# A change to a kernel

A Trainium2 kernel in Tile for eight cores. Each change is traced through the code before it is run; then its result is given, and at the end why.

## The inputs

From the reference program:

~~~python
kernel_name = 'mk_audio_tower_d1_tok_aud1d512_r4_cd9c0c'
~~~

The reference program's inputs, by name, type and shape, before any split over the cores:

~~~text
x: bfloat16 [4, 20000]
L0_tok_W: bfloat16 [48, 128]
L0_tok_b: bfloat16 [128]
L0_tok_effective_scale: bfloat16 [1]
L0_attn_q_real: bfloat16 [128]
L0_attn_q_imag: bfloat16 [128]
L0_attn_k_real: bfloat16 [128]
L0_attn_k_imag: bfloat16 [128]
L0_attn_v_real: bfloat16 [128]
L0_attn_v_imag: bfloat16 [128]
L0_ffn_W_router: bfloat16 [128, 8]
L0_ffn_W1: bfloat16 [8, 128, 512]
L0_ffn_b1: bfloat16 [8, 512]
L0_ffn_W2: bfloat16 [8, 512, 128]
L0_ffn_b2: bfloat16 [8, 128]
~~~

## The kernel

This version passes the check below.

~~~python
import re
import numpy as np
import ml_dtypes
import concourse.bass as bass
from concourse import mybir
F32 = mybir.dt.float32
BF16 = mybir.dt.bfloat16
ALU = mybir.AluOpType
ACT = mybir.ActivationFunctionType
AX = mybir.AxisListType
P = 104
HALF = 416
NK = 832
D = 128
E = 8
EPS = 1e-5
ORDER = """
qc S00 S01 mx00 V0 S11 S10 vc0 mx01 V1 S21 hc0 W1 mx11 S20 vc1 mc0 mx10 hc1 NT0 vc2 nc0a mx21 hc2 T01 mc1 hc3
mx20 T00 ex01 W1 ex00 NT1 mc2 S30 nc1a NT2 S31 nc2a mx30 PV0 mx31 T10 T11 rec0 ex10 mc3 W1 ac0 T20 bs0 ex11
x2_0 T21 ex20 NT3 W1 ag0 PV1 ln0 ex21 W1 sd0 rec1 rs0 XP0 ac1 nc3a PV2 xc0v bs1 x2_1 lg0 F00 ra0 F01 ag1 rb0
rl00a rec2 T30 rc0 T31 ln1 ac2 rd0 F02 sd1 re0 rl01a G00 x2_2 bs2 XP1 rf0 rl02a xc1v F03 rg0 cb0 rs1 G01 ag2
st00 ex31 lg1 F04 rl03a ra1 G02 st01 ex30 rb1 F10 rl04a rc1 G03 st02 PV3 ln2 rd1 st03 F05 rl10a re1 G04 rec3
F11 rl05a rf1 ac3 cb1 rg1 sd2 ctp0 G10 rl11a st04 x2_3 F06 bs3 XP2 G05 ctc0 st10 rl06a F07 xc2v ag3 lg2 rs2
st05 G11 rl07a F12 ra2 G06 rb2 st11 ln3 F13 rl12a rc2 bp0 st06 G07 rd2 rl13a F14 ba0 G12 re2 sd3 F20 rl14a
st07 rf2 st12 G13 rs3 cb2 rl20a F15 rg2 G14 st13 rl15a F16 XP3 G20 st14 rl16a F21 xc3v ctp1 G15 st20 rl21a F22
lg3 ctc1 G16 st15 rl22a F17 ra3 G21 rb3 st16 F23 rl17a rc3 bp1 G22 st21 rl23a F24 ba1 G17 st22 rd3 F30 rl24a
re3 G23 st17 F25 rl30a rf3 G24 st23 cb3 F31 rl25a rg3 G30 st24 F26 rl31a G25 st30 F32 rl26a ctp2 G31 st25
rl32a F27 ctc2 G26 st31 F33 rl27a bp2 G32 st26 rl33a F34 ba2 G27 st32 F35 rl34a G33 st27 F36 rl35a G34 st33
F37 rl36a st34 ctp3 G35 rl37a W1 G36 ctc3 st35 bp3 G37 st36 ba3 st37
"""
def input_shard_spec():
    return {"x": (("core_a", "core_b"), None)}
def _consts():
    n = np.arange(128)
    th = 2 * np.pi * (np.outer(n, n) % 128) / 128
    c = np.cos(th) / np.sqrt(128)
    s = np.sin(th) / np.sqrt(128)
    return np.concatenate([c, s], axis=1).astype(ml_dtypes.bfloat16)
I32 = mybir.dt.int32
def bc(ap, n):
    return bass.AP(ap.tensor, ap.offset, [*ap.ap, [0, n]])
def bc_mid(ap, n):
    a = list(ap.ap)
    return bass.AP(ap.tensor, ap.offset, [a[0], [0, n], *a[1:]])
def kernel(tc, ins, outs):
    nc = tc.nc
    v, sc, te, gp = nc.vector, nc.scalar, nc.tensor, nc.gpsimd
    with (
        tc.sbuf_pool(name="w", bufs=1) as w,
        tc.sbuf_pool(name="work", bufs=4) as wk,
        tc.psum_pool(name="ph", bufs=2) as ph,
        tc.psum_pool(name="py", bufs=2) as py,
        tc.psum_pool(name="pa", bufs=4) as pa,
        tc.manual_schedule(),
    ):
        body(tc, nc, v, sc, te, gp, ins, outs[0], w, wk, ph, py, pa)
def body(tc, nc, v, sc, te, gp, ins, out, w, wk, ph, py, pa):
    x = ins["x"]
    fil_src = {nm: ins["L0_attn_" + nm][:].unsqueeze(1) for nm in
               ["q_real", "k_real", "v_real", "q_imag", "k_imag", "v_imag"]}
    sc.preload_act_table_set("exp_and_others")
    wa = w.tile([128, D], BF16, name="wa")
    v.memset(wa[:], 0.0)
    sc.dma_start(out=wa[48:49, :], in_=ins["L0_tok_b"][:].unsqueeze(0))
    ident = w.tile([128, 128], BF16, name="ident")
    gp.memset(ident[:], 0.0)
    gp.affine_select(out=ident[:], in_=ident[:], compare_op=ALU.not_equal, fill=1.0, base=0,
                     pattern=[[-1, 128]], channel_multiplier=1)
    xr = w.tile([P, 2, 120], BF16, name="xr")
    x_ap = x[:, :]
    nc.sync.dma_start(out=xr[:], in_=bass.AP(x_ap.tensor, x_ap.offset, [[96, P], [9984, 2], [1, 120]]))
    nc.sync.dma_start(out=wa[0:48, :], in_=ins["L0_tok_W"][:, :])
    es = w.tile([P, 1], BF16, name="es")
    gp.dma_start(out=es[:], in_=bass.AP(ins["L0_tok_effective_scale"][:].tensor, 0, [[0, P], [1, 1]]))
    cst = w.tile([128, 256], BF16, name="cst")
    cdr = nc.inline_tensor(_consts(), name="consts_k")
    sc.dma_start(out=cst[:], in_=cdr[:, :])
    cm, sm = cst[:, 0:128], cst[:, 128:256]
    filb = w.tile([128, 6], BF16, name="filb")
    for i, nm in enumerate(["q_real", "k_real", "v_real", "q_imag", "k_imag", "v_imag"]):
        eng = (nc.sync, nc.sync, gp, sc, sc, gp)[i]
        eng.dma_start(out=filb[:, i : i + 1], in_=fil_src[nm])
    NPE = 4
    iden7 = w.tile([128, 128], BF16, name="iden7")
    gp.affine_select(out=iden7[:], in_=ident[:], compare_op=ALU.not_equal, fill=-1.0, base=-127,
                     pattern=[[0, 128]], channel_multiplier=1)
    w1r = w.tile([128, NPE, 512], BF16, name="w1r")
    w1 = w.tile([128, E, 512], BF16, name="w1")
    w1l = w.tile([127, E - NPE, 512], BF16, name="w1l")
    w2 = w.tile([128, E, 4, D], BF16, name="w2")
    w1_ap = ins["L0_ffn_W1"][:, :, :]
    for g in range(2):
        es_ = slice(2 * g, 2 * g + 2)
        nc.sync.dma_start(out=w1r[:, es_, :], in_=w1_ap[es_].rearrange("e c h -> c e h"))
    for g in range(2, 4):
        es_ = slice(2 * g, 2 * g + 2)
        nc.sync.dma_start(out=w1[0:127, es_, :], in_=w1_ap[es_, 0:127].rearrange("e c h -> c e h"))
        nc.sync.dma_start(
            out=w1l[:, 2 * g - NPE : 2 * g + 2 - NPE, :],
            in_=bass.AP(w1_ap.tensor, 2 * g * 65536 + 127 * 512, [[0, 127], [65536, 2], [1, 512]]),
        )
    nc.sync.dma_start(out=w1[127:128, :, :], in_=ins["L0_ffn_b1"][:, :].unsqueeze(0))
    for g in range(4):
        es_ = slice(2 * g, 2 * g + 2)
        nc.sync.dma_start(
            out=w2[:, es_], in_=ins["L0_ffn_W2"][:, :, :][es_].rearrange("e (k p) c -> p e k c", p=128)
        )
    wr = w.tile([128, E], BF16, name="wr")
    gp.dma_start(out=wr[:], in_=ins["L0_ffn_W_router"][:, :])
    wrl = w.tile([128, E], BF16, name="wrl")
    wr_ap = ins["L0_ffn_W_router"][:, :]
    gp.dma_start(out=wrl[:], in_=bass.AP(wr_ap.tensor, 127 * E, [[0, 128], [1, E]]))
    b2 = w.tile([128, D], BF16, name="b2")
    gp.memset(b2[:], 0.0)
    gp.dma_start(out=b2[0:E, :], in_=ins["L0_ffn_b2"][:, :])
    fz = w.tile([128, 512], BF16, name="fz")
    v.memset(fz[:], 0.0)
    segT = w.tile([128, NK], BF16, name="segT")
    v.memset(segT[:], 1.0)
    pidv = v.partition_id() % 2
    segS = w.tile([128, 896], BF16, name="segS")
    v.memset(segS[:], 0.0)
    bmat = w.tile([128, 49], BF16, name="bmat")
    v.memset(bmat[:], 0.0)
    wv = w.tile([128, D], BF16, name="wv")
    v.memset(wv[:], 0.0)
    vv = w.tile([128, 7, 132], BF16, name="vv")
    v.memset(vv[:, 0:6, 128:129], 1.0)
    v.memset(vv[:, 6, :], 0.0)
    v.memset(vv[0:64, 6, 128:129], 1.0)
    qt = w.tile([128, HALF], BF16, name="qt")
    x2 = w.tile([P, 4, D], BF16, name="x2")
    zt = w.tile([P, 4, 128], BF16, name="zt")
    cbt = w.tile([P, 4, 128], BF16, name="cbt")
    tie = w.tile([P, E], F32, name="tie")
    epst = w.tile([P, 1], F32, name="epst")
    wt = [None]
    def warm(n, cols=512):
        if wt[0] is None:
            wt[0] = pa.tile([128, 512], F32, name="warm", tag="t")
        for _ in range(n):
            te.matmul(wt[0][:, 0:cols], fz[:, 0:128], fz[:, 0:cols], start=True, stop=True)
    def filler(n):
        f = ph.tile([128, 512], F32, name="fillt", tag="t")
        for _ in range(n):
            te.matmul(f[:], fz[:, 0:128], fz[:], start=True, stop=True)
    warm(4)
    tt = w.tile([P, 6], F32, name="tt")
    sc.activation(tt[:, 0:1], es[:], ACT.Tanh)
    wsum = w.tile([49, 2], F32, name="wsum")
    wmu = w.tile([128, 2], BF16, name="wmu")
    v.memset(wmu[:], 0.0)
    wc = w.tile([49, D], BF16, name="wc")
    for h in range(2):
        ps = ph.tile([48, HALF], BF16, name="pseg", tag="t")
        for j in range(4):
            te.transpose(ps[:, j * P : (j + 1) * P], xr[:, h, 24 * j : 24 * j + 48], ident[0:P, 0:P])
        if h == 0:
            v.tensor_copy(segT[0:48, 0:HALF], ps[:])
        else:
            sc.copy(segT[0:48, HALF:NK], ps[:])
    warm(1, 384)
    v.tensor_reduce(wsum[:, 0:1], wa[0:49, :], AX.X, ALU.add)
    v.tensor_scalar(wsum[:, 1:2], wsum[:, 0:1], 1.0 / D, None, ALU.mult)
    v.tensor_scalar(wc[:], wa[0:49, :], wsum[:, 1:2], None, ALU.subtract)
    v.tensor_tensor(tt[:, 1:2], tt[:, 0:1], tt[:, 0:1], ALU.mult)
    v.tensor_scalar(tt[:, 3:4], tt[:, 0:1], 0.0, 2.0, ALU.is_ge, ALU.mult)
    v.tensor_scalar(tt[:, 1:2], tt[:, 1:2], 1e-30, None, ALU.max)
    v.tensor_scalar(tt[:, 3:4], tt[:, 3:4], 1.0, None, ALU.subtract)
    v.reciprocal(tt[:, 2:3], tt[:, 1:2])
    zp = [ph.tile([P, 4, D], F32, name="zp0", tag="t"), ph.tile([P, 2, D], F32, name="zp1", tag="t"),
          pa.tile([P, 2, D], F32, name="zp2", tag="t")]
    mp = pa.tile([P, 8, 2], F32, name="mp", tag="t")
    st = w.tile([P, 14, 8], F32, name="st")
    SS, U2, MEAN, VAR, EU, Y, A, S_, H, UN, TH, MM, R, RU = (st[:, i, :] for i in range(14))
    gm = w.tile([P, 3, 8], F32, name="gm")
    gown = w.tile([P, 3, 4], F32, name="gown")
    junk = w.tile([P, 6, D], BF16, name="junk")
    pw = py.tile([128, 49], BF16, name="pwt", tag="t")
    def zmm(o, i):
        te.matmul(o, segT[:, i * P : (i + 1) * P], wa[:], start=True, stop=True)
    for i in range(4):
        zmm(zp[0][:, i, :], i)
    for i in (6, 7, 4, 5):
        zmm(zp[1][:, i - 6, :] if i > 5 else zp[2][:, i - 4, :], i)
        if i == 7:
            te.transpose(pw[:], wc[:], ident[0:49, 0:49])
    bn = w.tile([P, 2, 6], F32, name="bn")
    bq = w.tile([P, 2, 2], F32, name="bq")
    for k in range(6):
        sc.activation(junk[:, k, :], zp[0][:, k, :] if k < 4 else zp[2][:, k - 4, :], ACT.Square,
                      accum_out=SS[:, k : k + 1])
    for k in range(2):
        v.bn_stats(bn[:, k, :], zp[1][:, k, :])
    wct = w.tile([128, 49], BF16, name="wct")
    v.tensor_copy(wct[:], pw[:])
    bm = bn[:, :, 1:6:3]
    v.scalar_tensor_tensor(bq[:], bm, 64.0, bm, ALU.mult, ALU.mult)
    v.tensor_copy(wmu[0:49, 0:1], wsum[:, 1:2])
    v.tensor_tensor(bq[:], bq[:], bn[:, :, 2:6:3], ALU.add)
    v.tensor_tensor(wmu[0:49, 1:2], wsum[:, 1:2], wmu[0:49, 0:1], ALU.subtract)
    v.tensor_reduce(SS[:, 6:8], bq[:], AX.X, ALU.add)
    warm(1)
    pcs = py.tile([128, 2, 49], F32, name="pcsw", tag="t")
    te.matmul(pcs[:, 0, :], cm, wct[:], start=True, stop=True)
    te.matmul(pcs[:, 1, :], sm, wct[:], start=True, stop=True)
    for i in range(8):
        te.matmul(mp[:, i, :], segT[:, i * P : (i + 1) * P], wmu[:], start=True, stop=True)
    pidt = te.partition_id() % 2
    t1 = w.tile([128, 2, 49], F32, name="t1")
    t2 = w.tile([128, 2, 49], F32, name="t2")
    sc.copy(t1[:], pcs[:])
    sc.copy(t2[:, 0, :], pcs[:, 1, :])
    sc.mul(t2[:, 1, :], pcs[:, 0, :], -1.0)
    gp.memset(zt[:], 0.0)
    gp.memset(cbt[:], 0.0)
    for e in range(E):
        gp.memset(tie[:, e : e + 1], e * 1e-6)
    gp.memset(epst[:], EPS)
    y = w.tile([128, 2, 3, 49], BF16, name="yfil")
    yt = w.tile([128, 2, 3, 98], F32, name="yt")
    for fs in (slice(0, 2), slice(2, 3)):
        n = fs.stop - fs.start
        for i, t in enumerate((t1, t2)):
            gp.tensor_tensor(yt[:, i, fs], bc_mid(t[:].rearrange("p a b -> p (a b)"), n),
                             bc(filb[:, 3 * i + fs.start : 3 * i + fs.stop], 98), ALU.mult)
        gp.tensor_tensor(
            y[:, :, fs].rearrange("p a f n -> p f a n"), yt[:, 0, fs].rearrange("p f (a n) -> p f a n", a=2),
            yt[:, 1, fs].rearrange("p f (a n) -> p f a n", a=2), ALU.add)
    gp.memset(segS[64:65, :], 1.0)
    wrp = w.tile([128, E], BF16, name="wrp")
    gp.tensor_tensor(wrp[:], wr[:], wrl[:], ALU.subtract)
    for e in range(NPE, E):
        gp.tensor_tensor(w1[0:127, e, :], w1[0:127, e, :], w1l[:, e - NPE, :], ALU.subtract)
    def w1pe(e):
        pc = ph.tile([127, 512], F32, name="pw1", tag="t")
        te.matmul(pc[:], iden7[:, 0:127], w1r[:, e, :], start=True, stop=True)
        sc.copy(w1[0:127, e, :], pc[:])
    w1pe(0)
    w1pe(1)
    warm(3)
    v.tensor_scalar(U2, SS, tt[:, 1:2], 1e-30, ALU.mult, ALU.max)
    v.tensor_reduce(MEAN, mp[:], AX.X, ALU.add)
    v.tensor_scalar(Y.bitcast(I32), U2.bitcast(I32), -0.5, 1597463007.0, ALU.mult, ALU.add)
    v.tensor_scalar(tt[:, 2:3], tt[:, 2:3], EPS, None, ALU.mult)
    v.tensor_tensor(A, Y, U2, ALU.mult)
    v.tensor_tensor(tt[:, 4:5], tt[:, 0:1], tt[:, 3:4], ALU.mult)
    v.tensor_tensor(S_, A, Y, ALU.mult)
    v.tensor_tensor(VAR, MEAN, MEAN, ALU.mult)
    v.tensor_scalar(H, S_, 0.375, -1.25, ALU.mult, ALU.add)
    v.scalar_tensor_tensor(VAR, SS, 1.0 / D, VAR, ALU.mult, ALU.subtract)
    v.tensor_tensor(H, H, S_, ALU.mult)
    v.tensor_scalar(EU, U2, tt[:, 2:3], None, ALU.mult)
    v.scalar_tensor_tensor(UN, H, 1.875, A, ALU.add, ALU.mult)
    sc.activation(TH, UN, ACT.Tanh)
    sc.preload_act_table_set("natural_log_exp_and_others")
    v.memset(qt[:], 0.0)
    v.scalar_tensor_tensor(RU, H, 1.875, Y, ALU.add, ALU.mult)
    ps = py.tile([128, 2, 49], F32, name="ppq", tag="t")
    te.matmul(ps[:], cm, y[:, 0, 0:2, :], start=True, stop=False)
    te.matmul(ps[:], sm, y[:, 1, 0:2, :], start=False, stop=True)
    pqk = w.tile([128, 2, 49], BF16, name="pqk")
    Y2, A2, S2, H2, VM, YM = (w.tile([P, 8], F32, name=f"ch{i}")[:] for i in range(6))
    v.scalar_tensor_tensor(VM, TH, 0.996, VAR, ALU.min, ALU.mult)
    v.tensor_scalar(MM, TH, 0.996, tt[:, 3:4], ALU.min, ALU.mult)
    v.scalar_tensor_tensor(VM, TH, 0.996, VM, ALU.min, ALU.mult)
    G = gm[:, 0, :]
    v.scalar_tensor_tensor(G, RU, tt[:, 4:5], MM, ALU.mult, ALU.mult)
    v.tensor_tensor(VM, VM, EU, ALU.add)
    v.tensor_copy(pqk[:], ps[:])
    warm(1)
    pbm = py.tile([49, 49], F32, name="pb", tag="t")
    te.matmul(pbm[:], pqk[:, 0, :], pqk[:, 1, :], start=True, stop=True)
    v.tensor_tensor(gm[:, 1, :], G, MEAN, ALU.mult)
    v.tensor_scalar(Y2.bitcast(I32), VM.bitcast(I32), -0.5, 1597463007.0, ALU.mult, ALU.add)
    v.tensor_scalar(gm[:, 2, :], gm[:, 1, :], -1.0, None, ALU.mult)
    v.tensor_tensor(A2, Y2, VM, ALU.mult)
    v.tensor_tensor(YM, Y2, MM, ALU.mult)
    v.tensor_tensor(S2, A2, Y2, ALU.mult)
    v.tensor_scalar(bmat[0:49, :], pbm[:], float(1.0 / np.sqrt(128.0)), None, ALU.mult)
    v.tensor_copy(gown[:], gm[:].rearrange("p a (h j) -> p a h j", h=2)[:, :, bass.ds(pidv, 1), :]
                  .rearrange("p a o j -> p a (o j)"))
    v.tensor_scalar(H2, S2, 0.375, -1.25, ALU.mult, ALU.add)
    v.tensor_tensor(H2, H2, S2, ALU.mult)
    v.scalar_tensor_tensor(R, H2, 1.875, YM, ALU.add, ALU.mult)
    pq = py.tile([P, 4, 49], F32, name="pq", tag="t")
    for j in range(4):
        te.matmul(pq[:, j, :], segT[:, bass.ds(pidt * HALF + j * P, P)], bmat[:], start=True, stop=True)
    w1pe(2)
    zown = ph.tile([P, 4, D], F32, name="zown", tag="t")
    for j in range(4):
        te.matmul(zown[:, j, :], segT[:, bass.ds(pidt * HALF + j * P, P)], wa[:], start=True, stop=True)
    w1pe(3)
    pwv = py.tile([49, D], F32, name="pwv", tag="t")
    te.matmul(pwv[:], y[:, 0, 2, :], cm, start=True, stop=False)
    te.matmul(pwv[:], y[:, 1, 2, :], sm, start=False, stop=True)
    sc.copy(wv[0:49, :], pwv[:])
    warm(2)
    hres = w.tile([P, 4, D], F32, name="hres")
    def t_hc(j):
        sc.activation(hres[:, j, :], zown[:, j, :], ACT.Identity, bias=gown[:, 2, j : j + 1],
                      scale=gown[:, 0, j : j + 1])
    ws = w.tile([P, 2, 4, 49], BF16, name="ws")
    qs = w.tile([P, 4, 49], BF16, name="qs")
    xb = xr[:]
    r4 = R.rearrange("p (h j) -> p h j", h=2)
    sc.copy(ws[:, :, :, 48], r4)
    rown = r4[:, bass.ds(pidv, 1), :].rearrange("p o j -> p (o j)")
    v.tensor_tensor(qs[:], pq[:], bc(rown, 49), ALU.mult)
    for h in range(2):
        xwin = bass.AP(xb.tensor, xb.offset + 120 * h, [xb.ap[0], [24, 4], [1, 48]])
        v.tensor_tensor(ws[:, h, :, 0:48], xwin, bc(r4[:, h, :], 48), ALU.mult)
    pqt = pa.tile([49, HALF], BF16, name="pqt", tag="t")
    for j in range(4):
        te.transpose(pqt[:, j * P : (j + 1) * P], qs[:, j, :], ident[0:P, 0:P])
    sc.copy(qt[0:49, 0:P], pqt[:, 0:P])
    for h in range(2):
        ps = pa.tile([49, HALF], BF16, name="pseg2", tag="t")
        for j in range(4):
            te.transpose(ps[:, j * P : (j + 1) * P], ws[:, h, j, :], ident[0:P, 0:P])
        if h == 0:
            v.tensor_copy(segS[0:49, 0:HALF], ps[:])
            v.tensor_copy(segS[0:49, NK:896], ps[:, 0:64])
        else:
            sc.copy(segS[0:49, HALF:NK], ps[:])
    x2T = w.tile([128, 4, P], BF16, name="x2T")
    acc = w.tile([P, 4, D], F32, name="acc")
    CC = w.tile([P, 4, E], F32, name="cc")
    ct = w.tile([128, 4, P], BF16, name="ct")
    rt = w.tile([P, 4, 4, E], F32, name="rt")
    sm_ = w.tile([P, 4, 16], F32, name="small")
    pt, sb = {}, {}
    def t_qc():
        sc.copy(qt[0:49, P:HALF], pqt[:, P:HALF])
    def t_V(g):
        vp = pt["V", g] = py.tile([128, 4, D], F32, name="vp", tag="t")
        for i in range(4 if g == 0 else 3):
            c = 4 * g + i
            te.matmul(vp[:, i, :], segS[:, c * 128 : (c + 1) * 128], wv[:], start=True, stop=True)
    def t_vc(k):
        if k == 0:
            sc.copy(vv[:, 0:4, 0:D], pt["V", 0][:])
        elif k == 1:
            sc.copy(vv[:, 4:6, 0:D], pt["V", 1][:, 0:2, :])
        else:
            sc.copy(vv[0:64, 6, 0:D], pt["V", 1][0:64, 2, :])
    nmx = w.tile([P, 4, 2], F32, name="nmx")
    def t_S(j, h):
        s = pt["S", j, h] = pa.tile([P, HALF], F32, name="s", tag="t")
        te.matmul(s[:], qt[:, j * P : (j + 1) * P], segS[:, h * HALF : (h + 1) * HALF], start=True, stop=True)
    def t_mx(j, h):
        v.tensor_reduce(nmx[:, j, h : h + 1], pt["S", j, h][:], AX.X, ALU.max, negate=True)
    def t_mc(j):
        v.tensor_tensor(zt[:, j, 64:65], nmx[:, j, 0:1], nmx[:, j, 1:2], ALU.min)
    def t_NT(j):
        nt = pt["NT", j] = pa.tile([128, P], F32, name="nt", tag="t")
        te.matmul(nt[:], zt[:, j, :], ident[0:P, 0:P], start=True, stop=True)
    def copy(eng, o, i):
        if eng == "ACT":
            sc.copy(o, i)
        else:
            v.tensor_copy(o, i)
    def t_nc(j, eng="ACT"):
        copy(eng, qt[64:65, j * P : (j + 1) * P], pt["NT", j][64:65, :])
    def t_T(j, b):
        sT = pt["T", j, b] = pa.tile([128, 4, 128], F32, name="sT", tag="t")
        for i in range(4 - b):
            c = 4 * b + i
            te.matmul(sT[:, i, 0:P], segS[:, c * 128 : (c + 1) * 128], qt[:, j * P : (j + 1) * P],
                      start=True, stop=True)
    def t_ex(j, b):
        if ("pT", j) not in sb:
            sb["pT", j] = wk.tile([128, 7, P], BF16, name="pT")
        sc.activation(sb["pT", j][:, 4 * b : 7 if b else 4, :], pt["T", j, b][:, 0 : 4 - b, 0:P], ACT.Exp)
    def t_PV(j):
        op = pt["PV", j] = pa.tile([P, 129], F32, name="op", tag="t")
        for c in range(7):
            te.matmul(op[:], sb["pT", j][:, c, :], vv[:, c, 0:129], start=c == 0, stop=c == 6)
    def col(j, k, n=1):
        return sm_[:, j, k : k + n]
    def t_rec(j):
        v.reciprocal(col(j, 0), pt["PV", j][:, 128:129])
    def t_ac(j):
        v.scalar_tensor_tensor(acc[:, j, :], pt["PV", j][:, 0:D], col(j, 0), hres[:, j, :], ALU.mult, ALU.add)
    def t_bs(j):
        v.bn_stats(col(j, 1, 6), acc[:, j, :])
    def t_ag(j):
        v.bn_aggr(col(j, 7, 2), col(j, 1, 6))
    def t_ln(j):
        sc.activation(col(j, 9), col(j, 8), ACT.Ln, bias=epst[:, 0:1])
    def t_rs(j):
        sc.activation(col(j, 10), col(j, 9), ACT.Exp, scale=-0.5)
    def t_x2(j, eng="ACT"):
        (v if eng == "DVE" else gp).tensor_copy(x2[:, j, 0:127], acc[:, j, 0:127])
    def t_sd(j):
        sc.activation(x2[:, j, 127:128], col(j, 9), ACT.Exp, scale=0.5)
    def t_XP(j):
        pt["XP", j] = pa.tile([128, P], BF16, name="xp", tag="t")
        te.transpose(pt["XP", j][:], x2[:, j, :], ident[0:P, 0:P])
    def t_xc(j, eng="DVE"):
        copy(eng, x2T[:, j, :], pt["XP", j][:])
    def t_lg(j):
        pt["lg", j] = pa.tile([P, E], F32, name="lg", tag="t")
        te.matmul(pt["lg", j][:], x2T[:, j, :], wrp[:], start=True, stop=True)
    def t_ra(j):
        v.scalar_tensor_tensor(rt[:, j, 0], pt["lg", j][:], col(j, 10), tie[:], ALU.mult, ALU.subtract)
    def t_rb(j):
        v.max(rt[:, j, 1], rt[:, j, 0])
    def t_rc(j):
        v.tensor_scalar(rt[:, j, 2], rt[:, j, 0], rt[:, j, 1, 0:1], None, ALU.subtract)
    def t_rd(j):
        sc.activation(rt[:, j, 2], rt[:, j, 2], ACT.Exp)
    def t_re(j):
        v.scalar_tensor_tensor(rt[:, j, 3], rt[:, j, 0], rt[:, j, 1, 1:2], rt[:, j, 2], ALU.is_ge, ALU.mult,
                               accum_out=col(j, 11))
    def t_rf(j):
        v.reciprocal(col(j, 12), col(j, 11))
    def t_rg(j):
        v.tensor_scalar(CC[:, j], rt[:, j, 3], col(j, 12), col(j, 10), ALU.mult, ALU.mult)
    def t_cb(j):
        gp.tensor_scalar(cbt[:, j, 0:E], rt[:, j, 3], col(j, 12), None, ALU.mult)
    def t_ctp(j):
        pt["ct", j] = pa.tile([128, P], BF16, name="ctp", tag="t")
        te.transpose(pt["ct", j][:], cbt[:, j, :], ident[0:P, 0:P])
    def t_ctc(j):
        sc.copy(ct[:, j, :], pt["ct", j][:])
    def t_bp(j):
        pt["bp", j] = pa.tile([P, D], F32, name="bp", tag="t")
        te.matmul(pt["bp", j][:], ct[:, j, :], b2[:], start=True, stop=True)
    def t_ba(j):
        v.scalar_tensor_tensor(acc[:, j, :], pt["bp", j][:], gown[:, 1, j : j + 1], acc[:, j, :], ALU.add, ALU.add)
    fin = w.tile([P, 4, D], BF16, name="fin")
    def t_F(j, e):
        f = pt["F", j, e] = ph.tile([128, HALF], F32, name="hps", tag="t")
        for k in range(4):
            te.matmul(f[:, k * P : (k + 1) * P], w1[:, e, k * 128 : (k + 1) * 128], x2T[:, j, :],
                      start=True, stop=True)
    def t_rl(j, e, eng="ACT"):
        h = sb["h", j, e] = wk.tile([128, HALF], BF16, name="ht", bufs=4)
        if eng == "ACT":
            sc.activation(h[:], pt["F", j, e][:], ACT.Relu)
        else:
            v.tensor_scalar(h[:], pt["F", j, e][:], 0.0, None, ALU.max)
    def t_G(j, e):
        yp = pt["G", j, e] = py.tile([P, D], F32, name="yp", tag="t")
        for k in range(4):
            te.matmul(yp[:], sb["h", j, e][:, k * P : (k + 1) * P], w2[:, e, k, :], start=k == 0, stop=k == 3)
    def t_st(j, e):
        v.scalar_tensor_tensor(fin[:, j, :] if e == E - 1 else acc[:, j, :], pt["G", j, e][:],
                               CC[:, j, e : e + 1], acc[:, j, :], ALU.mult, ALU.add)
    tasks = dict(
        hc=t_hc, qc=t_qc, V=t_V, vc=t_vc, S=t_S, mx=t_mx, mc=t_mc, NT=t_NT, nc=t_nc, T=t_T, ex=t_ex, PV=t_PV,
        rec=t_rec, ac=t_ac, bs=t_bs, ag=t_ag, ln=t_ln, rs=t_rs, sd=t_sd, x2_=t_x2, XP=t_XP, xc=t_xc, lg=t_lg, ra=t_ra,
        rb=t_rb, rc=t_rc, rd=t_rd, re=t_re, rf=t_rf, rg=t_rg, cb=t_cb, ctp=t_ctp, ctc=t_ctc, bp=t_bp, ba=t_ba,
        F=t_F, rl=t_rl, G=t_G, st=t_st,
    )
    every = w.tile([P, 8, 4, D], BF16, name="every")
    o = out[:, :, :].rearrange("b (h p j) d -> p (b h) j d", h=2, j=4)
    with tc.collective(replica_groups=[list(range(8))], shared_outs=[every[:]], sems=4) as cc:
        recv = cc.sems
        for word in ORDER.split():
            name, args, eng = re.fullmatch(r"([A-Za-z]+(?:2_)?)(\d*)([av]?)", word).groups()
            kw = {"eng": {"a": "ACT", "v": "DVE"}[eng]} if eng else {}
            if name == "W":
                filler(int(args))
                continue
            tasks[name](*(int(c) for c in args), **kw)
            if name == "st" and args[1] == "7":
                j = int(args[0])
                inc = cc.remote_dma_broadcast_einops(
                    every[:, :, j, :], fin[:, j, :], remote_sem=recv[j], repeat="R p f -> S p R f"
                )
                cc.wait_inc(recv[j], inc, acquire=[every[:, :, j, :]])
                if j % 2 == 1:
                    nc.sync.dma_start(out=o[:, :, j - 1 : j + 1, :], in_=every[:, :, j - 1 : j + 1, :])
~~~

## The check

Each version is built for the chip and then run in the instruction-level simulator with its race detector on. The run must end, and the outputs must be finite and agree with the reference within bounds. A version can fail by a data race, a semaphore race, a deadlock, NaN or inf, wrong values, a read of memory that it has not written, or a refusal by the build. The simulator fills memory that was never written with NaN and refuses most reads of bytes that still belong to an earlier tile. Tile gives a tile its slot at its first write; tiles of one tag take their slots in the order in which the code first writes them, while other ready work may be reordered; a deadlock over slots is found when the kernel is built.

## Change 1, to the kernel above

~~~diff
--- before.py
+++ after.py
@@ -15,18 +15,18 @@
 E = 8
 EPS = 1e-5
 ORDER = """
-qc S00 S01 mx00 V0 S11 S10 vc0 mx01 V1 S21 hc0 W1 mx11 S20 vc1 mc0 mx10 hc1 NT0 vc2 nc0a mx21 hc2 T01 mc1 hc3
-mx20 T00 ex01 W1 ex00 NT1 mc2 S30 nc1a NT2 S31 nc2a mx30 PV0 mx31 T10 T11 rec0 ex10 mc3 W1 ac0 T20 bs0 ex11
-x2_0 T21 ex20 NT3 W1 ag0 PV1 ln0 ex21 W1 sd0 rec1 rs0 XP0 ac1 nc3a PV2 xc0v bs1 x2_1 lg0 F00 ra0 F01 ag1 rb0
-rl00a rec2 T30 rc0 T31 ln1 ac2 rd0 F02 sd1 re0 rl01a G00 x2_2 bs2 XP1 rf0 rl02a xc1v F03 rg0 cb0 rs1 G01 ag2
-st00 ex31 lg1 F04 rl03a ra1 G02 st01 ex30 rb1 F10 rl04a rc1 G03 st02 PV3 ln2 rd1 st03 F05 rl10a re1 G04 rec3
-F11 rl05a rf1 ac3 cb1 rg1 sd2 ctp0 G10 rl11a st04 x2_3 F06 bs3 XP2 G05 ctc0 st10 rl06a F07 xc2v ag3 lg2 rs2
-st05 G11 rl07a F12 ra2 G06 rb2 st11 ln3 F13 rl12a rc2 bp0 st06 G07 rd2 rl13a F14 ba0 G12 re2 sd3 F20 rl14a
-st07 rf2 st12 G13 rs3 cb2 rl20a F15 rg2 G14 st13 rl15a F16 XP3 G20 st14 rl16a F21 xc3v ctp1 G15 st20 rl21a F22
-lg3 ctc1 G16 st15 rl22a F17 ra3 G21 rb3 st16 F23 rl17a rc3 bp1 G22 st21 rl23a F24 ba1 G17 st22 rd3 F30 rl24a
-re3 G23 st17 F25 rl30a rf3 G24 st23 cb3 F31 rl25a rg3 G30 st24 F26 rl31a G25 st30 F32 rl26a ctp2 G31 st25
-rl32a F27 ctc2 G26 st31 F33 rl27a bp2 G32 st26 rl33a F34 ba2 G27 st32 F35 rl34a G33 st27 F36 rl35a G34 st33
-F37 rl36a st34 ctp3 G35 rl37a W1 G36 ctc3 st35 bp3 G37 st36 ba3 st37
+S01 qc W1 hc3 mx01 S00 S10 hc0 mx00 S11 S21 hc1 V0 mx10 hc2 S20 vc0 V1 mc0 mx11 W1 NT0 vc1 W1 mx21 nc0a W1 vc2
+T00 mc1 mx20 T01 ex00 W1 W1 ex01 mc2 NT1 NT2 S31 nc1v PV0 nc2v mx31 T10 T11 rec0 ac0 ex10 T21 T20 ex11 bs0 S30
+x2_0v ag0 ex21 PV1 ln0 mx30 ex20 sd0 mc3 rs0 rec1 ac1 NT3 XP0 PV2 xc0a x2_1 nc3a bs1 lg0 F00 ag1 F01 ra0 rec2
+ln1 T30 rb0 rl00a ac2 T31 rc0 sd1 x2_2 bs2 rs1 F02 rd0 rl01a XP1 ag2 G00 re0 rl02a xc1v rf0 G01 rg0 cb0 F04
+ex31 st00 F03 ex30 lg1 G02 rl03a st01 PV3 ra1 st02 rl04a ctp0 G03 rb1 ln2 rec3 rc1 F05 ctc0 ac3 sd2 F10 rs2
+st03 rd1 rl05a bp0 G04 x2_3 bs3 rl10a re1 XP2 F11 st04 rf1 G05 xc2a ag3 rl11a rg1 F12 cb1 st05 lg2 ln3 G10
+rl12a ba0 F06 G11 ra2 rs3 st10 ctp1 rl06a F13 rb2 G12 st11 ctc1 rl13a F20 rc2 G06 st12 rd2 bp1 rl20a F14 re2
+st06 G13 sd3 rl14a rf2 F07 ba1 cb2 st13 G20 rl07a rg2 F21 G14 st20 rl21a F22 st14 XP3 G07 xc3v rl22a F15 st07
+lg3 ctp2 G21 ra3 rl15a F30 rb3 G22 st21 ctc2 rl30a F31 rc3 st22 G15 rd3 rl31a F32 re3 G30 st15 rl32a rf3 F33
+G31 cb3 rg3 rl33a F34 st30 ctp3 bp2 st31 rl34a G32 ba2 F35 ctc3 G33 st32 rl35a F36 G34 st33 rl36a bp3 F37 st34
+G35 rl37a ba3 F23 G36 st35 rl23a F24 G37 st36 rl24a F16 st37 G23 rl16a F25 G24 st23 rl25a F17 G16 st24 rl17a
+F26 st16 G25 rl26a F27 G17 st25 rl27a G26 st17 st26 G27 st27
 """
 def input_shard_spec():
     return {"x": (("core_a", "core_b"), None)}
@@ -144,7 +144,8 @@
         f = ph.tile([128, 512], F32, name="fillt", tag="t")
         for _ in range(n):
             te.matmul(f[:], fz[:, 0:128], fz[:], start=True, stop=True)
-    warm(4)
+    pidt = te.partition_id() % 2
+    warm(3)
     tt = w.tile([P, 6], F32, name="tt")
     sc.activation(tt[:, 0:1], es[:], ACT.Tanh)
     wsum = w.tile([49, 2], F32, name="wsum")
@@ -206,7 +207,6 @@
     te.matmul(pcs[:, 1, :], sm, wct[:], start=True, stop=True)
     for i in range(8):
         te.matmul(mp[:, i, :], segT[:, i * P : (i + 1) * P], wmu[:], start=True, stop=True)
-    pidt = te.partition_id() % 2
     t1 = w.tile([128, 2, 49], F32, name="t1")
     t2 = w.tile([128, 2, 49], F32, name="t2")
     sc.copy(t1[:], pcs[:])
@@ -260,6 +260,8 @@
     te.matmul(ps[:], cm, y[:, 0, 0:2, :], start=True, stop=False)
     te.matmul(ps[:], sm, y[:, 1, 0:2, :], start=False, stop=True)
     pqk = w.tile([128, 2, 49], BF16, name="pqk")
+    w1pe(2)
+    w1pe(3)
     Y2, A2, S2, H2, VM, YM = (w.tile([P, 8], F32, name=f"ch{i}")[:] for i in range(6))
     v.scalar_tensor_tensor(VM, TH, 0.996, VAR, ALU.min, ALU.mult)
     v.tensor_scalar(MM, TH, 0.996, tt[:, 3:4], ALU.min, ALU.mult)
@@ -286,15 +288,12 @@
     pq = py.tile([P, 4, 49], F32, name="pq", tag="t")
     for j in range(4):
         te.matmul(pq[:, j, :], segT[:, bass.ds(pidt * HALF + j * P, P)], bmat[:], start=True, stop=True)
-    w1pe(2)
+    pwv = py.tile([49, D], F32, name="pwv", tag="t")
+    te.matmul(pwv[:], y[:, 0, 2, :], cm, start=True, stop=False)
+    te.matmul(pwv[:], y[:, 1, 2, :], sm, start=False, stop=True)
     zown = ph.tile([P, 4, D], F32, name="zown", tag="t")
     for j in range(4):
         te.matmul(zown[:, j, :], segT[:, bass.ds(pidt * HALF + j * P, P)], wa[:], start=True, stop=True)
-    w1pe(3)
-    pwv = py.tile([49, D], F32, name="pwv", tag="t")
-    te.matmul(pwv[:], y[:, 0, 2, :], cm, start=True, stop=False)
-    te.matmul(pwv[:], y[:, 1, 2, :], sm, start=False, stop=True)
-    sc.copy(wv[0:49, :], pwv[:])
     warm(2)
     hres = w.tile([P, 4, D], F32, name="hres")
     def t_hc(j):
@@ -305,6 +304,7 @@
     xb = xr[:]
     r4 = R.rearrange("p (h j) -> p h j", h=2)
     sc.copy(ws[:, :, :, 48], r4)
+    sc.copy(wv[0:49, :], pwv[:])
     rown = r4[:, bass.ds(pidv, 1), :].rearrange("p o j -> p (o j)")
     v.tensor_tensor(qs[:], pq[:], bc(rown, 49), ALU.mult)
     for h in range(2):
~~~

### Trace

1. The hunks, in order.
 - `ORDER`: every task word is reshuffled. It touches the `ph` (2 slots), `py` (2) and `pa` (4) tags, the `ht` tag (4), `acc`, `fin`, `every`, and semaphores `recv[0..3]`.
 - `pidt = te.partition_id() % 2` moves ahead of the first warm-up, and `warm(4)` becomes `warm(3)`. This touches a PE register value and the `warm` tile in `pa`.
 - The old `pidt` line is removed.
 - `w1pe(2)` and `w1pe(3)` move to just after the `ppq` matmuls. They touch `ph` and `w1[0:127, 2:4]`.
 - `pwv` now comes before `zown` (`py`, `ph`).
 - `sc.copy(wv...)` moves behind `sc.copy(ws[:, :, :, 48], r4)`.

2. `pidt`. Its first uses are `segT[:, bass.ds(pidt * HALF + j * P, P)]` for `pq` and `zown`, both later than either position. The maximum end is 416+312+104 = 832 = NK. One fewer warm matmul only overwrites a scratch bank less often. Closed.

3. `w1pe(2)`, `w1pe(3)`. Could the `ph` slots cycle? The two slots hold `pw1` 0 and 1, whose readers `sc.copy(w1[0:127, e, :], pc[:])` are on ACT before the `TH` activation. The new copies sit after `TH` on ACT. `TH` needs `UN`, which needs `SS`, `tt` and the DVE chain, and none of these reads a PE result later than `mp`. PE then reaches `pbm`, which waits on `pqk`, copied by DVE from `ps`. The helper binds `pc`, not `ps`, so `v.tensor_copy(pqk[:], ps[:])` still reads `ppq`. No cycle.

4. `pq`, `pwv`, `zown`. In `py`, `pq` takes the slot of `ppq` (last read `pqk`), and `pwv` takes that of `pb` (last read by the `bmat` scale). `zown` needs a `pw1` slot whose ACT copy is already queued. The `wv` copy now waits for `R` through its ACT neighbour. `R` needs only the DVE chain, and `V0` is the first reader of `wv`. Closed.

5. `pa` in the new ORDER, counting tiles from first write to last read. `S01` beside `pqt` makes 2, and `qc` frees `pqt`. `S00 S10`, `mx00`, `S11 S21` makes 3; `mx10`, `S20` is 3; `mx11`, `NT0` is 3. Middle: `NT1 NT2 S31` is 3; `nc1v`, `PV0` is 3; after `nc2v mx31`, `T10 T11` is 3; `ac0 ex10 T21 T20` is 3; `ex11`, `S30` is 3; `ex21`, `PV1` is 3. Then `NT3 XP0 PV2` is 3, and `T30`, `T31`, `XP1` is 3. Later counts stay at 2 or below (`XP3`, `lg3`, `ctp2`, `ctp3 bp2`). Four slots suffice.

6. `ph`. `zown` lives until `hc2`, with single fillers in the other slot. `F00 F01`, `rl00a`, `F02`, `rl01a`, `rl02a`, then `F04 F03` (swapped), `rl03a`, `rl04a`, `F05`, `F10`: never above 2. At the end, `F25`, `F17`, `F26`, `F27` each follow the relu two tiles back. `ht`: the count between `rl` and `G` runs 1 to 2, under 4. Closed.

7. `py` with `yp`. `G00 G01 st00 G02 st01 st02 G03`; middle `G11 st10 G12 st11 G06 st12 st06 G13`; last `G24 st23 G16 st24 st16 G25 G17 st25 G26 st17 st26 G27 st27`. Each third tile follows a completed `st` read. No slot deadlock.

8. Attention order. Does `S01` before `qc` read unwritten columns? `t_S(0,1)` reads `qt[:, 0:P]`, written by `sc.copy(qt[0:49, 0:P], pqt[:, 0:P])`, with the remaining rows zeroed. `S10` follows `qc`. Each `nc` write of row 64 follows both `S` and `mx` of its j and precedes its `T`: `nc0a` before `T00`, `nc1v` before `T10`, `nc2v` before `T21`, `nc3a` before `T30`. `vc2` precedes `PV0`; `ex31` and `ex30` precede `PV3`.

9. Norm and router. `sd`, `x2_` precede each `XP`; `rs` precedes each `ra`. `rg0` precedes `st00`, `rg1` precedes `st10`, `rg2` precedes `st20`, `rg3` precedes `st30`. `cb` precedes `ctp` for all j. `x2_0v` selects DVE, an ordinary SBUF copy. Closed.

10. Partial sums into `fin`. `t_st` with e = 7 writes `fin` from the `acc` of that moment. For j=0, `ba0` and `st00..st06` precede `st07`. For j=3, `ba3` and `st30..st36` precede `st37`. For j=1, `st16` precedes `st17`; for j=2, `st26` precedes `st27`. Values in `fin` are complete.

11. Order of the blocks. The e = 7 words now occur as `st07`, `st37`, `st17`, `st27`; before, they were 0, 1, 2, 3. Does the loop depend on that? The broadcast uses `every[:, :, j, :]`, `fin[:, j, :]`, `recv[j]`, keyed by j, so each semaphore has one round. The output is not keyed so: `if j % 2 == 1:` issues `nc.sync.dma_start(out=o[:, :, j - 1 : j + 1, :], in_=every[:, :, j - 1 : j + 1, :])`.
 - Trip 1, j=0: broadcast, wait on `recv[0]`, no output.
 - Trip 2, j=3: broadcast, `cc.wait_inc(recv[3], inc, acquire=[every[:, :, 3, :]])`, then output of `every[:, :, 2:4, :]`.
 - Trip 3, j=1: output of `every[:, :, 0:2, :]`; both halves have been acquired.
 - Trip 4, j=2: broadcast and wait, with no output because 2 % 2 is 0.

12. Who writes `every[:, :, 2, :]` before the trip 2 read? `every = w.tile([P, 8, 4, D], ...)` has no memset; its only writers are the eight cores' broadcasts. The j=2 broadcast reads `fin[:, 2, :]`, written at `st27`, the last word. At `st37` the words `G23` through `G27` have not been issued, so on every core the j=2 send lies later in the code than the j=3 output. On the receiving core, the wait on `recv[3]` covers block 3 only. Block 2 is 8*128 bf16 values per partition that nobody has written.

13. Could a later DMA cover it? No further DMA of rows 2:4 exists, since trip 4 issues none. Even if the bytes were harmless, `out` for block 2 would never receive its values.

14. Is there also a race? Another core's j=2 broadcast lands in these bytes, and nothing makes that core wait for this core's output DMA to finish reading. The Trainium skill's DMA page gives ordering only through the completion semaphore, and `recv[3]` does not order the remote j=2 write with this read. So an unordered pair exists too. It needs the second access, which comes about five `G` groups of j=2, plus `G16` and `G17`, after `st37`. The read of unwritten bytes comes first in program order.

15. Weighing. Slot counts, register move and `wv` move all close. The certain fault is the output DMA at `st37` reading `every[:, :, 2, :]` before any broadcast of block 2. The forecast is a read of never-written memory; the cross-core race on the same bytes ranks second.

Verdict before the run: it reads memory that it has not written, or goes out of bounds (chance of passing: 3 in 100).

### Result

The version read memory that it had not written, or went out of bounds.

~~~text
concourse.bass_interp.WorkerFailure: Worker process crashed during simulation: 1 (exit code 1), 3 (exit code 1), 4 (exit code 1), 6 (exit code 1), 7 (exit code 1), 8 (exit code 1)
Worker 1 raised RuntimeError: Attempt to read data for sbuf tensor every_405 (id: 66) accessed memory that's partially uninitialized
(The other workers' errors are in this exception's `raised`, and on stderr.)
~~~

## Trying a fix

Step 12 found this fault: `every_405`, read on worker 1, is the tile `every`. The output issued after `st37` takes rows 2:4, but block 2 is sent only after `st27`. The repair must issue each pair after its later block in this ORDER: 1 and 2.

~~~diff
--- before.py
+++ after.py
@@ -472,4 +472,5 @@
                 )
                 cc.wait_inc(recv[j], inc, acquire=[every[:, :, j, :]])
-                if j % 2 == 1:
-                    nc.sync.dma_start(out=o[:, :, j - 1 : j + 1, :], in_=every[:, :, j - 1 : j + 1, :])
+                if j in (1, 2):
+                    g = j - j % 2
+                    nc.sync.dma_start(out=o[:, :, g : g + 2, :], in_=every[:, :, g : g + 2, :])
~~~

Blocks finish as 0, 3, 1, 2. At j=1 the output takes rows 0:2, both acquired; at j=2 it takes rows 2:4, after `recv[3]` and `recv[2]` are declared. Each row is output once, and the read of block 2 is now ordered after the peers' writes. No tile, slot or semaphore is added. The remaining risk is a value fault or race in the reshuffled words that the crash hid; a recount finds none. Chance of passing: 92 in 100.

The patched version passed the check.

The pass confirms the first forecast: the patch cures the read in the simulator, though the patched version was not run on a chip. It keeps all of change 1 and adds no wait beyond the two blocks that each output reads. It gives up generality: `if j in (1, 2):` fits only an `ORDER` in which block 0 finishes before block 1 and block 3 before block 2, and the order 0, 1, 2, 3 would output rows 2:4 before block 3 is sent, so the test must move with `ORDER`.

## Why change 1 failed

The rule that decides the case is the settled one on `cc.wait_inc`: it makes this core's later accesses of the acquired buffer wait, here `every[:, :, 3, :]`, so the wait on `recv[3]` says nothing about block 2. Before the change the blocks finished as 0, 1, 2, 3, and that order protected these lines.

A chip would be harmed too (not run): the output would copy whatever block 2 of `every` held.

The trace in hindsight. The forecast was right, and by the real cause. Steps 11 and 12 decided it, and both hold.

Step 6 is false where it says of `ht` "the count between `rl` and `G` runs 1 to 2". It falls to 0 after `G02`, and reaches 3 at `rl34a`, with the tiles of `rl32a`, `rl33a` and `rl34a` live before `G32`. That is still within the 4 slots, so its closing holds.

Step 4 says too much with "`R` needs only the DVE chain": `MM` and `VM` read `TH`, which ACT computes. `TH` stands before the `ws` and `wv` copies on ACT, so its closing holds too.

The recounts of `pa`, `ph` and `py` agree with the trace. The failing run settles which fault is met first and shows nothing of the race in step 14. In the patched version that race is absent, because the output of rows 2:4 waits for `recv[2]` and `recv[3]`.

To carry over. When a task order is reshuffled, list the order in which the finishing words now occur, and check each output that covers several blocks: every block it reads must have been sent and acquired by then, whatever its index parity.
